# A change to a kernel

A Trainium2 kernel in raw Bass. Each change is traced through the code before it is run; then its result is given, and at the end why.

## The inputs

From the reference program:

~~~python
kernel_name = 'mk_early_fusion_d1_tok_img512_r4_da2184'
~~~

The reference program's inputs, by name, type and shape:

~~~text
x: float32 [16, 3, 224, 224]
txt: float32 [16, 128, 128]
L0_tok_W: float32 [128, 2352]
L0_tok_b: float32 [128]
L0_tok_class_token: float32 [1, 128]
L0_tok_pos_embed: float32 [65, 128]
L0_attn_Wqk: float32 [128, 256]
L0_attn_bqk: float32 [256]
L0_attn_lepe_w: float32 [128, 1, 3]
L0_attn_lepe_b: float32 [128]
L0_ffn_gate_w: float32 [8, 128]
L0_ffn_biases: float32 [8]
L0_ffn_w1: float32 [8, 128, 256]
L0_ffn_w3: float32 [8, 128, 256]
L0_ffn_w2: float32 [8, 256, 128]
L0_ffn_sw1: float32 [128, 256]
L0_ffn_sw3: float32 [128, 256]
L0_ffn_sw2: float32 [256, 128]
~~~

## The kernel

This version passes the check below. Parts that the changes do not touch are left out, as marked.

~~~python
import numpy as np
import concourse.bass as bass
from concourse import mybir
from contextlib import ExitStack
F32 = mybir.dt.float32
F32R = mybir.dt.float32r
BF16 = mybir.dt.bfloat16
I32 = mybir.dt.int32
U32 = mybir.dt.uint32
ALU = mybir.AluOpType
ACT = mybir.ActivationFunctionType
AX = mybir.AxisListType
P = 128
B, CH, IMG, GRID = 16, 3, 224, 8
PATCH = IMG // GRID
IN_D = CH * PATCH * PATCH
KB = IN_D // P
KR = IN_D - KB * P
D = 128
NP_, NT = GRID * GRID, 128
SEQ = 1 + NP_ + NT
NTOK = B * SEQ
H, HD = 8, 16
G = B // 2
LN_EPS, Z_EPS = 1e-5, 1e-6
E, HID = 8, 256
J = 3 * G + 1
CLS = J - 1
NID = J * P
CAP = 3328
TILES = (2 * NTOK - E) // P + E
ROW = D + 1
BIG = 1 << 20
U = 8
SLOTS = 2
FIRST = [(0, 4), (4, 9), (9, 14), (14, KB)]
FIRST_AT = {a: i for i, (a, _) in enumerate(FIRST)}
assert TILES % U == 0 and U % SLOTS == 0 and CAP >= NTOK + P and CAP % 256 == 0
C_ID, C_TRI, C_MASK = 0, P, 2 * P
C_COS = 3 * P
C_SIN = C_COS + 2 * HD
C_CHOICE = C_SIN + 2 * HD
C_RANK = C_CHOICE + E
C_BASE = C_RANK + E
C_ONES = C_BASE + E
C_HALF = C_ONES + E
C_SPLIT = C_HALF + 6
C_VALID = C_SPLIT + 4
C_BUF = C_VALID + 1
C_TILE = C_BUF + U
NCONST = C_TILE + 2
def constants():
# ... lines 53 to 55 left out
    head = np.arange(P) // HD
    c[:, C_MASK:C_MASK + P] = (head[:, None] == head[None, :]) / SEQ
    inv = 1.0 / 10000.0 ** (np.arange(0, HD, 2, dtype=np.float32) / HD)
    freq = np.outer(np.arange(SEQ, dtype=np.float32), inv).astype(np.float32)
# ... lines 60 to 75 left out
    c[:, C_TILE + 1] = P * np.arange(P)
    return c
def destinations():
    flat = np.arange(J)[None, :, None] * P + np.arange(P)[:, None, None]
    ids = flat + np.arange(2)[None, None, :] * NID
    return np.concatenate([ids.reshape(P, 2 * J), np.full((P, 1), BIG)], 1).astype(np.int32)
def build(nc, patches, txt, w_tok, cls, pos, wqk, bqk, small, gate_b,
          w1, w3, w2, sw1, sw3, sw2, consts, dests, out):
    xs_dram = nc.dram_tensor("xs_dram", [E * CAP + P, ROW], F32).ap()
    y_dram = nc.dram_tensor("y_dram", [2 * NID, D], F32).ap()
    ctx = ExitStack()
    with ctx:
        def sb(name, shape, dt=F32):
            return ctx.enter_context(nc.sbuf_tensor(name, shape, dt))
        def pb(name):
            return ctx.enter_context(nc.psum_tensor(name, [P, 512], F32))
        def sem(name):
            return ctx.enter_context(nc.semaphore(name))
        def sems(name, n):
            return [sem(f"{name}{i}") for i in range(n)]
        cst = sb("cst", [P, NCONST])
        ident, mask = cst[:, C_ID:C_ID + P], cst[:, C_MASK:C_MASK + P]
        dest_sb = sb("dest_sb", [P, 2 * J + 1], I32)
        wt = sb("wt", [P, KB, D])
        wt_rest = sb("wt_rest", [KR + 1, D])
        cols = sb("cols", [P, 4 + E])
        gate_sb = cols[:, 4:4 + E]
        posb = sb("posb", [P, D])
        cls_in = sb("cls_in", [B, 2, D])
        wqk_sb = sb("wqk_sb", [P, 2 * D])
        bq_in = sb("bq_in", [4, 2 * D])
        bq_part = sb("bq_part", [4, 2, 2 * D])
        bq_h = sb("bq_h", [4, 3, 2 * D], BF16)
        bq_sel = sb("bq_sel", [4, 2, 2 * D])
        bq = sb("bq", [4, 2 * D], BF16)
        gateb_sb = sb("gateb_sb", [P, E])
        tri_b = sb("tri_b", [P, P], BF16)
        ones_b = sb("ones_b", [P, P], BF16)
        base_b = sb("base_b", [1, 4, E], BF16)
        cosx = sb("cosx", [P, 3, 2 * D])
        sinx = sb("sinx", [P, 3, 2 * D])
        w13 = sb("w13", [P, E, 2 * HID])
        w2_sb = sb("w2_sb", [P, E, 2, D])
        sw13 = sb("sw13", [P, 2 * HID])
        sw2_sb = sb("sw2_sb", [P, 2, D])
        xp_both = sb("xp_both", [P, 2, KB, P])
        xp = [xp_both[:, i] for i in range(2)]
        xr = [sb(f"xr{i}", [KR + 16, P]) for i in range(2)]
        hrow = sb("hrow", [P, J, D])
        st1, st2 = sb("st1", [P, J, 6]), sb("st2", [P, J, 6])
        mv1, mv2 = sb("mv1", [P, J, 2]), sb("mv2", [P, J, 2])
        lv1, lv2 = sb("lv1", [P, J]), sb("lv2", [P, J])
        rs1, rs2 = sb("rs1", [P, J]), sb("rs2", [P, J])
        nm1, nm2 = sb("nm1", [P, J]), sb("nm2", [P, J])
        xrow = [sb(f"xrow{i}", [P, 3, D]) for i in range(2)]
        xm = [sb(f"xm{i}", [P, 2, D]) for i in range(2)]
        xT = [sb(f"xT{i}", [P, 2 * SEQ]) for i in range(2)]
        att = sb("att", [P, 5, 3, 2 * D])
        ex, ft, cc, ss, rr = (att[:, i, :, :] for i in range(5))
# ... lines 135 to 150 left out
        bank = [pb(f"bank{i}") for i in range(8)]
        GATE_AT, PLACE_AT, TOTAL_AT = 400, 440, 480
# ... lines 153 to 193 left out
        hmT = [att[:, 2, u, :].rearrange("p (m t) -> p m t", m=2) for u in range(2)]
        ys = [att[:, 3:5].rearrange("p a t c -> p (a t c)")[:, D * u:D * u + D] for u in range(U)]
        goal = [sb(f"goal{u}", [P, ROW - D]) for u in range(U)]
        y_rows = xd[:].rearrange("p j k r -> p (j k r)")[:, 0:2 * J * D].rearrange("p (k j d) -> p k j d", k=2, d=D)
        YC = 6
        CHUNKS = [(a, min(a + YC, J)) for a in range(0, J, YC)]
        FINISHED = (0, 1, 2, 4, 3)
# ... lines 201 to 205 left out
        chain = sem("chain")
        small_set, bq_done = sem("small_set"), sem("bq_done")
        cls_dve, cls_act, cls_pe = sem("cls_dve"), sem("cls_act"), sem("cls_pe")
        C_STAT, C_NM, C_FT, C_KVC = 1, 2, 3, 4
        C_LV, C_RS, C_ROW, C_COL, C_EX, C_SET = 1, 2, 3, 6, 7, 10
        C_ROWT, C_QK, C_QKT, C_KV = 1, 2, 3, 4
# ... lines 212 to 217 left out
        qka_done, qkb_done, exa_done, exb_done, fta_done, ftb_done = (
            sem(n) for n in ("qka_done", "qkb_done", "exa_done", "exb_done", "fta_done", "ftb_done"))
# ... lines 220 to 242 left out
        y_sent = sems("y_sent", U)
# ... lines 244 to 246 left out
        def after(eng, s, value):
            if not isinstance(value, int) or value > 0:
                eng.wait_ge(s, value)
        def tiles_of(g):
            return list(range(3 * g, 3 * g + 3)) + ([CLS] if g == G - 1 else [])
        def rows_of(j):
            return B if j == CLS else P
        def text_cols(ap, at, b):
            return ap[:, at:at + 2 * NT].rearrange("p (t b) -> p t b", b=2)[:, :, b]
        def texts_of(ap, first, end):
            return ap[:, 3 * first:3 * end].rearrange("p (g t) -> p g t", t=3)[:, :, 1:3]
        def of_batch(ap, b):
            return ap.rearrange("p (t b) -> p t b", b=2)[:, :, b]
        def up_banks(c, m):
            return [(5, 7), (2, 1), (4, 0)][(2 * c + m + (2 if c > EARLY else 0)) % 3]
        SH = G + 1
        EARLY = 6
        def hidden_of(c, m):
            return xrow[m][:].rearrange("p t d -> p (t d)") if c == EARLY else sh_h[m]
        def weighed_by_act(c):
            a, b = CHUNKS[c]
            return a if a == CLS else (a + b) // 2 if b == CLS else b
        def shared_cols(c):
            return (384 * c, 384) if c < G else (CLS * P, B)
        def slot(u, back):
            return (u - back) % SLOTS
        def turns(n, u, back):
            k = (u - back) // SLOTS + 1
            return n * (U // SLOTS) + k
        def exists(n, u, back):
            return 0 <= U * n + u - back < TILES
        def expert_steps(eng, step, depth):
            for t in range(TILES + depth):
                step(t // U, t % U)
        def out_views(c):
            a, b = CHUNKS[c]
            if a == CLS:
                return [(out.rearrange("(b s) d -> b s d", s=SEQ)[:, 0, :], hrow[0:B, CLS, :])]
            g0, g1 = a // 3, b // 3
            o = out.rearrange("(g b s) d -> s b g d", b=2, s=SEQ)
            h = hrow[:, a:b, :].rearrange("p (g t) d -> p t g d", t=3)
            views = [(o[1 + NP_:SEQ, i, g0:g1, :], h[:, 1 + i]) for i in range(2)]
            return views + [(o[1:1 + NP_, :, g, :], hrow[:, 3 * g, :]) for g in range(g0, g1)]
        @block.sync
        def _(sp):
            w_of_block = w_tok[0:KB * P, :].rearrange("(q k) h -> q k h", k=KB)
            def patches_of(g):
                return patches[g * IN_D:g * IN_D + KB * P, :].rearrange("(q k) t -> q k t", k=KB)
# ... lines 295 to 318 left out
            def loaded_values(name, ap, n, low, high):
                regs = [sp.alloc_register(f"{name}{i}") for i in range(n)]
                sp.reg_load(regs, ap)
                return [sp.snap(r, donate=True, min_val=low, max_val=high) for r in regs]
# ... lines 323 to 334 left out
            def tiles_needed(k):
                return [sp.value_load(tab_n[0:1, k, u:u + 1], min_val=16, max_val=16 * (TILES // U)) for u in range(U)]
# ... lines 337 to 346 left out
            for k in range(2):
                for u in range(U):
                    sp.wait_ge(y_sent[u], needed[k][u])
                for c, (a, b) in enumerate(CHUNKS):
                    rows = rows_of(a)
# ... lines 352 to 358 left out
            for u in range(U):
                sp.wait_ge(y_sent[u], 16 * (TILES // U))
            sp.wait_ge(out_sent, 16 * sum(len(out_views(c)) for c in range(len(CHUNKS))))
        @block.scalar
        def _(act):
            A = nc.scalar.activation
            act.dma_start(cls_in[:, 0, :], cls[:, :].broadcast_to([B, D])).then_inc(s_cls, 16)
            act.dma_start(cls_in[:, 1, :], pos[0:1, :].broadcast_to([B, D])).then_inc(s_cls, 16)
            act.dma_start(cst[:], consts[:, :]).then_inc(s_cst, 16)
            act.dma_start(wqk_sb[:], wqk[:, :]).then_inc(s_wqk, 16)
            act.dma_start(bq_in[:], bqk[:, :].broadcast_to([4, 2 * D])).then_inc(s_bq, 16)
            act.dma_start(posb[:], pos[1:1 + P, :]).then_inc(s_pos, 16)
# ... lines 371 to 375 left out
            def inverse_log(g):
                act.wait_ge(den_done, g + 1)
                A(zl[:], bank[0 if g == G - 1 else 5][:, 0:2 * SEQ], ACT.Ln, bias=Z_EPS).then_inc(zl_done, 1)
            def inverse(g):
                act.wait_ge(zl_done, g + 1)
                after(act, ot_done, g)
                A(zr[:], zl[:], ACT.Exp, scale=-1.0).then_inc(zr_done, 1)
            def columns2(g):
                act.wait_ge(x2_turned, g + 1)
                nc.scalar.copy(x2T[:, 3 * P * g:3 * P * g + 3 * P], bank[6][:, 0:3 * P]).then_inc(x2T_done, 1)
            def columns1(g):
                act.wait_ge(xt_turned, g + 1)
                after(act, hl_done, g - 1)
                nc.scalar.copy(xT[g % 2][:, 2:2 * SEQ], bank[2][:, 0:2 * (SEQ - 1)]).then_inc(xT_done, 1)
            def scores(g):
                act.wait_ge(gate_done, g + 1)
                nc.scalar.copy(sc[:, 3 * g:3 * g + 3, :], bank[6][:, GATE_AT:GATE_AT + 3 * E].rearrange(
                    "p (j e) -> p j e", e=E)).then_inc(sc_done, 1)
            def exps_most(g):
                act.wait_ge(qka_done, g + 1)
                after(act, ftb_done, g)
                A(ex[:, 0:2, :], bank[0][:].rearrange("p (t c) -> p t c", t=2), ACT.Exp, bias=-1.0).then_inc(exa_done, 1)
            def exps_rest(g):
                act.wait_ge(qkb_done, g + 1)
                A(ex[:, 2, :], bank[1][:, 0:2 * D], ACT.Exp, bias=-1.0).then_inc(exb_done, 1)
            def centre_tap(g):
                act.wait_ge(xT_done, g + 1)
                after(act, s_done, g - 1)
                A(hl[g % 2][:], xT[g % 2][:], ACT.Identity, bias=cols[:, 3:4], scale=cols[:, 1:2]).then_inc(lc_done, 1)
            def queries(g):
                act.wait_ge(qT_done, g + 1)
                after(act, num_done, g)
                nc.scalar.copy(qq[:, 0, 1:SEQ, :].rearrange("p t b -> p (t b)"), bank[2][:, 0:2 * (SEQ - 1)]).then_inc(qc_done, 1)
            def turned_queries(g):
                act.wait_ge(qrT_done, g + 1)
                after(act, num_done, g)
                nc.scalar.copy(qq[:, 1, 1:SEQ, :].rearrange("p t b -> p (t b)"), bank[3][:, 0:2 * (SEQ - 1)]).then_inc(qrc_done, 1)
            def rstd1(g):
                act.wait_ge(st1_done, g + 1)
                at = slice(3 * g, 3 * g + 1)
                A(lv1[:, at], mv1[:, at, 1], ACT.Ln, bias=LN_EPS).then_inc(lv1_done, 1)
                act.wait_ge(lv1_done, g + 1)
                A(rs1[:, at], lv1[:, at], ACT.Exp, scale=-0.5).then_inc(rs1_done, 1)
            def rstd_texts(turn, first, end):
                act.wait_ge(stx_done, end)
                A(texts_of(lv1, first, end), texts_of(mv1[:, :, 1], first, end), ACT.Ln, bias=LN_EPS).then_inc(lvx_done, 1)
                act.wait_ge(lvx_done, turn)
                A(texts_of(rs1, first, end), texts_of(lv1, first, end), ACT.Exp, scale=-0.5).then_inc(rsx_done, 1)
            def rstd2(g):
                act.wait_ge(st2_done, g + 1)
                at = slice(3 * g, 3 * g + 3)
                A(lv2[:, at], mv2[:, at, 1], ACT.Ln, bias=LN_EPS).then_inc(lv2_done, 1)
                act.wait_ge(lv2_done, g + 1)
                A(rs2[:, at], lv2[:, at], ACT.Exp, scale=-0.5).then_inc(rs2_done, 1)
            def key_sums(g):
                act.wait_ge(kst_done, g + 1)
                for b in range(2):
                    last = A(ksm[:, b, :], mask, ACT.Copy, scale=kst[:, b:b + 1])
                last.then_inc(ksm_done, 1)
            def row1(g, t):
                j = 3 * g + t
                return A(xrow[g % 2][:, t, :], hrow[:, j, :], ACT.Identity, bias=nm1[:, j:j + 1], scale=rs1[:, j:j + 1])
            def norm_texts(g):
                act.wait_ge(nmx_done, min(g, 2) + 1)
                after(act, kv_done, g - 1)
                row1(g, 1)
                row1(g, 2).then_inc(xtext_done, 1)
            def norm_patches(g):
                act.wait_ge(nm1_done, g + 1)
                after(act, kv_done, g - 1)
                row1(g, 0).then_inc(xrow_done, 1)
            def by_turns(g):
                act.wait_ge(xrow_done, g + 1)
                after(act, kv_done, g - 1)
                for b in range(2):
                    last = A(xm[g % 2][:, b, :], xrow[g % 2][:, 0, :], ACT.Copy, scale=cst[:, C_HALF + b:C_HALF + b + 1])
                last.then_inc(xm_done, 1)
            def norm2(g):
                act.wait_ge(nm2_done, g + 1)
                for j in range(3 * g, 3 * g + 3):
                    last = A(xd[:, j, :, 0:D], hrow[:, j, :].rearrange("p (o d) -> p o d", o=1).broadcast_to([P, 2, D]),
                             ACT.Identity, bias=nm2[:, j:j + 1], scale=rs2[:, j:j + 1])
                last.then_inc(x2_done, 1)
# ... lines 459 to 466 left out
            for i in range(2):
                nc.scalar.copy(xT[i][:, 0:2], bank[6][:, 0:2]).then_inc(cls_act, 1)
            act.wait_ge(cls_pe, C_QK)
            A(ex_c[:], bank[1][0:B, 0:2 * D], ACT.Exp, bias=-1.0).then_inc(cls_act, 1)
            act.wait_ge(s_cols, 32)
            def round_w13(e):
                part = slice(e * 2 * HID, (e + 1) * 2 * HID)
                nc.scalar.copy(w13_h[:, part], w13_flat[:, part]).then_inc(wh_done, 1)
# ... lines 475 to 514 left out
            def shared_silu(c, m):
                n = shared_cols(c)[1]
                act.wait_ge(sh_up, 2 * c + m + 1)
                after(act, sh_mul, 2 * c - 1 + m)
                A(sh_s[m][:, 0:n], bank[up_banks(c, m)[0]][:, 0:n], ACT.Silu).then_inc(sh_act, 1)
# ... lines 520 to 585 left out
            def gate(n, u):
                at, q = slot(u, 0), u % 2
                act.wait_ge(up_done[at], turns(n, u, 0))
                after(act, hm_done[slot(u, 2)], turns(n, u, 2))
                A(hs[q][:], bank[2 + q][:, 0:HID], ACT.Silu).then_inc(silu_done[at], 1)
            def turned(n, u):
                at, q = slot(u, 1), (u - 1) % 2
                act.wait_ge(th_done[at], turns(n, u, 1))
                after(act, dn_done[slot(u, 3)], turns(n, u, 3))
                nc.scalar.copy(hmT[q][:], bank[4 + q][:, 0:HID].rearrange("p (m t) -> p m t", m=2)).then_inc(hmT_done[at], 1)
            def result(n, u):
                at, q, buf = slot(u, 2), u % 2, (u - 2) % U
                act.wait_ge(dn_done[at], turns(n, u, 2))
                after(act, y_sent[buf], 16 * (n - 1 if u < 2 else n))
                nc.scalar.copy(ys[buf][:], bank[6 + q][:, 0:D]).then_inc(ys_done[at], 1)
            def act_step(n, u):
                if exists(n, u, 0):
                    gate(n, u)
                if exists(n, u, 1):
                    turned(n, u)
                if exists(n, u, 2):
                    result(n, u)
            expert_steps(act, act_step, 2)
            def second_results(c):
                a = CHUNKS[c][0]
                act.wait_ge(y_loaded[1][c], 16)
                for j in range(a, weighed_by_act(c)):
                    last = A(y_rows[:, 1, j, :], y_rows[:, 1, j, :], ACT.Copy, scale=weight[:, 1, j:j + 1])
                last.then_inc(scaled, 1)
# ... lines 615 to 628 left out
        def _(pool):
            for i in range(2):
                nc.gpsimd.memset(xr[i][:], 1.0).then_inc(ones_set, 1)
            nc.gpsimd.memset(pad, 0.0).then_inc(pad_set, 1)
            pool.wait_ge(s_cst, 16)
            for table, at in ((cosx, C_COS), (sinx, C_SIN)):
                for t in range(3):
                    src = cst[:, at + HD * min(t, 1):at + HD * min(t, 1) + HD]
                    nc.gpsimd.tensor_copy(table[:, t, :].rearrange("p (h d) -> p h d", d=HD),
                                          src.rearrange("p (h d) -> p h d", h=1).broadcast_to([P, 2 * H, HD])
                                          ).then_inc(turns_set, 1)
            pool.wait_ge(s_ids, 16)
            pool.wait_ge(pad_set, 1)
            nc.gpsimd.tensor_copy(pad[:, D:D + 1].bitcast(I32), dest_sb[:, 2 * J:2 * J + 1]).then_inc(pad_set, 1)
            nc.gpsimd.tensor_copy(xd[:, :, :, D:D + 1].bitcast(I32),
                                  dest_sb[:, 0:2 * J].rearrange("p (j k o) -> p j k o", k=2, o=1)
                                  ).then_inc(ids_ready, 1)
            pool.wait_ge(ids_ready, 1)
            for g in range(G):
                pool.wait_ge(pos_done, g + 1)
                pool.wait_ge(x2_done, g + 2 if g == G - 1 else g + 1)
                if g == G - 1:
                    pool.wait_ge(twice_done, len(tiles_of(g)))
                for j in tiles_of(g):
                    rows = rows_of(j)
                    for k in range(2):
                        nc.gpsimd.indirect_dma_start(
                            out=xs_dram[:, :], out_offset=bass.IndirectOffsetOnAxis(ap=pos_i[0:rows, j, k:k + 1], axis=0),
                            in_=xd[0:rows, j, k, :], in_offset=None).then_inc(scattered, 16)
            bound_reg = pool.alloc_register("bound")
            pool.reg_mov(bound_reg, 2 * NID - 1)
            bound = pool.snap(bound_reg)
            for t in range(TILES):
                u = t % U
                pool.wait_ge(ys_done[t % SLOTS], t // SLOTS + 1)
                nc.gpsimd.indirect_dma_start(
                    out=y_dram[:, :],
                    out_offset=bass.IndirectOffsetOnAxis(ap=goal[u][:, 0:1].bitcast(I32), axis=0),
                    in_=ys[u][:], in_offset=None, bounds_check=bound, oob_is_err=False).then_inc(y_sent[u], 16)
        @block.vector
        def _(dve):
            V = nc.vector
            steps = [0]
            def then(ins):
                steps[0] += 1
                ins.then_inc(chain, 1)
                dve.wait_ge(chain, steps[0])
            def tile_stats(st, mv, tiles, s, seen):
                for j in tiles:
                    V.bn_stats(st[0:rows_of(j), j, :], hrow[0:rows_of(j), j, :]).then_inc(s, 1)
                seen[0] += len(tiles)
                dve.wait_ge(s, seen[0])
                for j in tiles:
                    last = V.bn_aggr(mv[0:rows_of(j), j, :], st[0:rows_of(j), j, :])
                return last
            seen1, seen2 = [0], [0]
            def less_mean(nm, mv, rs, rows, at):
                return V.scalar_tensor_tensor(out=nm[0:rows, at], in0=mv[0:rows, at, 0], scalar=-1.0, in1=rs[0:rows, at],
                                              op0=ALU.mult, op1=ALU.mult)
            def text_stats(g):
                dve.wait_ge(txt_loaded[min(g, 2)], 32 if g >= 2 else 16)
                tile_stats(st1, mv1, [3 * g + 1, 3 * g + 2], bs1, seen1).then_inc(stx_done, 1)
            def mean_texts(turn, first, end):
                dve.wait_ge(rsx_done, turn)
                V.scalar_tensor_tensor(out=texts_of(nm1, first, end), in0=texts_of(mv1[:, :, 0], first, end), scalar=-1.0,
                                       in1=texts_of(rs1, first, end), op0=ALU.mult, op1=ALU.mult).then_inc(nmx_done, 1)
            def patch_rows(g):
                dve.wait_ge(tok_done, g + 1)
                V.tensor_tensor(hrow[:, 3 * g, :], bank[3 if g == 1 else 7][:, 0:D], posb[:], ALU.mult).then_inc(hp_done, 1)
            def patch_stats(g):
                dve.wait_ge(hp_done, g + 1)
                tile_stats(st1, mv1, [3 * g], bs1, seen1).then_inc(st1_done, 1)
            def mean1(g):
                dve.wait_ge(rs1_done, g + 1)
                less_mean(nm1, mv1, rs1, P, slice(3 * g, 3 * g + 1)).then_inc(nm1_done, 1)
            def mean2(g):
                dve.wait_ge(rs2_done, g + 1)
                less_mean(nm2, mv2, rs2, P, slice(3 * g, 3 * g + 3)).then_inc(nm2_done, 1)
            def elu_most(g):
                dve.wait_ge(exa_done, g + 1)
                after(dve, ks_done, g)
                V.scalar_tensor_tensor(out=ft[:, 0:2, :], in0=ex[:, 0:2, :], scalar=1.0,
                                       in1=bank[0][:].rearrange("p (t c) -> p t c", t=2),
                                       op0=ALU.min, op1=ALU.max).then_inc(fta_done, 1)
            def elu_rest(g):
                dve.wait_ge(exb_done, g + 1)
                V.scalar_tensor_tensor(out=ft[:, 2, :], in0=ex[:, 2, :], scalar=1.0, in1=bank[1][:, 0:2 * D],
                                       op0=ALU.min, op1=ALU.max).then_inc(ftb_done, 1)
            def turn_parts(g):
                dve.wait_ge(fta_done, g + 1)
                dve.wait_ge(ftb_done, g + 1)
                f = ft[:].rearrange("p t (h a e) -> p (t h) a e", a=2, e=HD // 2)
                V.tensor_tensor(ss[:].rearrange("p t (h a e) -> p (t h) a e", a=2, e=HD // 2), f[:, :, ::-1, :],
                                sinx[:].rearrange("p t (h a e) -> p (t h) a e", a=2, e=HD // 2), ALU.mult)
                V.tensor_tensor(cc[:], ft[:], cosx[:], ALU.mult).then_inc(cs_done, 1)
            def turn(g):
                dve.wait_ge(cs_done, g + 1)
                after(dve, kv_done, g)
                after(dve, qrT_done, g)
                V.tensor_tensor(rr[:], cc[:], ss[:], ALU.add).then_inc(rr_done, 1)
            def heads(g):
                dve.wait_ge(kv_done, g + 1)
                after(dve, num_done, g)
                after(dve, ksm_done, g)
                V.tensor_tensor(kst[:], bank[4][:, 2 * D:2 * D + 2], kc[:].broadcast_to([P, 2]), ALU.add).then_inc(kst_done, 1)
                V.tensor_tensor(kvt[:], bank[4][:, 0:2 * D].rearrange("p (b c) -> p b c", b=2),
                                mask.rearrange("p (o c) -> p o c", o=1).broadcast_to([P, 2, D]), ALU.mult).then_inc(kvt_done, 1)
                dve.wait_ge(kvt_done, g + 1)
                V.tensor_tensor(kvm[:], kvt[:], kv_c[:].rearrange("p (o c) -> p o c", o=1).broadcast_to([P, 2, D]),
                                ALU.add).then_inc(kvm_done, 1)
            def tap_before(g):
                x, y, n = xT[g % 2], hl[g % 2], 2 * (SEQ - 1)
                dve.wait_ge(lc_done, g + 1)
                V.scalar_tensor_tensor(out=y[:, 2:2 + n], in0=x[:, 0:n], scalar=cols[:, 0:1], in1=y[:, 2:2 + n],
                                       op0=ALU.mult, op1=ALU.add).then_inc(tap_done, 1)
            def tap_behind(g):
                x, y, n = xT[g % 2], hl[g % 2], 2 * (SEQ - 1)
                dve.wait_ge(tap_done, g + 1)
                V.scalar_tensor_tensor(out=y[:, 0:n], in0=x[:, 2:2 + n], scalar=cols[:, 2:3], in1=y[:, 0:n],
                                       op0=ALU.mult, op1=ALU.add).then_inc(hl_done, 1)
            def attended(g):
                dve.wait_ge(zr_done, g + 1)
                dve.wait_ge(num_done, g + 1)
                V.tensor_tensor(ot[:], bank[4][:, 0:2 * SEQ], zr[:], ALU.mult).then_inc(ot_done, 1)
            def mixed(g):
                dve.wait_ge(ot_done, g + 1)
                dve.wait_ge(hl_done, g + 1)
                V.tensor_tensor(s_all[:, g, :], ot[:], hl[g % 2][:], ALU.add).then_inc(s_done, 1)
            def second_rows(g):
                dve.wait_ge(sr_done, g + 1)
                at = slice(3 * g, 3 * g + 3)
                V.tensor_tensor(hrow[:, at, :], bank[3][:, 0:3 * D].rearrange("p (t d) -> p t d", t=3), hrow[:, at, :],
                                ALU.add).then_inc(h2_done, 1)
            def second_stats(g):
                dve.wait_ge(h2_done, g + 1)
                tile_stats(st2, mv2, [3 * g, 3 * g + 1, 3 * g + 2], bs2, seen2).then_inc(st2_done, 1)
            def raw_best(g):
                for j in tiles_of(g):
                    V.max(raw8[:, j, :], sc[:, j, :]).then_inc(raw_done, 1)
            def choices(g):
# ... lines 769 to 785 left out
                if g == G - 1:
                    then(V.tensor_scalar(pick[:, CLS], pick[:, CLS], cst[:, C_VALID:C_VALID + 1], None, ALU.mult))
                then(V.tensor_tensor(bc[g][:, 1:1 + n, :], pick[:, a:b, 0, :], pick[:, a:b, 1, :], ALU.add))
                after_this = total[:] if g == G - 1 else bc[g + 1][:, 0, :]
# ... lines 790 to 793 left out
            def positions(g):
# ... lines 795 to 797 left out
                V.tensor_tensor(prod[:, a:b], pick[:, a:b],
                                bank[6][:, PLACE_AT:PLACE_AT + n * E].rearrange("p (j k e) -> p j k e", k=1, e=E)
                                .broadcast_to([P, n, 2, E]), ALU.mult).then_inc(pr_done, 1)
                dve.wait_ge(pr_done, g + 1)
                V.tensor_reduce(pos_2[:, a:b, :], prod[:, a:b], AX.X, ALU.add).then_inc(slots_done, 1)
                dve.wait_ge(slots_done, g + 1)
                with nc.allow_low_precision(reason="whole numbers below 2 ** 24"):
                    V.tensor_reduce(pos_i[:, a:b, 0], pos_2[:, a:b, :], AX.X, ALU.min)
                    V.tensor_reduce(pos_i[:, a:b, 1], pos_2[:, a:b, :], AX.X, ALU.max).then_inc(pos_done, 1)
            dve.wait_ge(s_cls, 32)
            then(V.tensor_tensor(hrow[0:B, CLS, :], cls_in[:, 0, :], cls_in[:, 1, :], ALU.mult))
            tile_stats(st1, mv1, [CLS], bs1, seen1).then_inc(cls_dve, 1)
            V.memset(sc[:], 0.0).then_inc(small_set, 1)
            V.memset(ones_b[:], 1.0).then_inc(small_set, 1)
            dve.wait_ge(cls_act, C_RS)
            dve.wait_ge(cls_dve, C_STAT)
            less_mean(nm1, mv1, rs1, B, slice(CLS, J)).then_inc(cls_dve, 1)
            dve.wait_ge(s_bq, 16)
            dve.wait_ge(s_cst, 16)
            split = cst[0:4, C_SPLIT:C_SPLIT + 4]
            then(V.tensor_copy(bq_h[:, 0, :], bq_in[:]))
            then(V.tensor_tensor(bq_part[:, 0, :], bq_in[:], bq_h[:, 0, :], ALU.subtract))
            then(V.tensor_copy(bq_h[:, 1, :], bq_part[:, 0, :]))
            then(V.tensor_tensor(bq_part[:, 1, :], bq_part[:, 0, :], bq_h[:, 1, :], ALU.subtract))
            then(V.tensor_copy(bq_h[:, 2, :], bq_part[:, 1, :]))
            then(V.tensor_scalar(bq_sel[:, 0, :], bq_h[:, 0, :], split[:, 0:1], split[:, 3:4], ALU.mult, ALU.add))
            then(V.scalar_tensor_tensor(out=bq_sel[:, 1, :], in0=bq_h[:, 1, :], scalar=split[:, 1:2], in1=bq_sel[:, 0, :],
                                        op0=ALU.mult, op1=ALU.add))
            V.scalar_tensor_tensor(out=bq[:], in0=bq_h[:, 2, :], scalar=split[:, 2:3], in1=bq_sel[:, 1, :],
                                   op0=ALU.mult, op1=ALU.add).then_inc(bq_done, 1)
            V.tensor_copy(tri_b[:], cst[:, C_TRI:C_TRI + P]).then_inc(small_set, 1)
            V.tensor_copy(base_b[:], cst[0:1, C_BASE:C_BASE + E].rearrange("p (o e) -> p o e", o=1)
                          .broadcast_to([1, 4, E])).then_inc(small_set, 1)
            text_stats(0)
            dve.wait_ge(cls_act, C_EX)
            V.scalar_tensor_tensor(out=ft_c[:], in0=ex_c[:], scalar=1.0, in1=bank[1][0:B, 0:2 * D],
                                   op0=ALU.min, op1=ALU.max).then_inc(cls_dve, 1)
            mean_texts(1, 0, 1)
            dve.wait_ge(s_pos, 16)
            patch_rows(0)
            patch_stats(0)
            dve.wait_ge(cls_pe, C_KV)
            V.tensor_tensor(kv_c[:], bank[5][:, 0:D], mask, ALU.mult).then_inc(cls_dve, 1)
            mean1(0)
            text_stats(1)
            dve.wait_ge(turns_set, 6)
            dve.wait_ge(s_cols, 32)
            dve.wait_ge(cls_act, C_SET)
            dve.wait_ge(cls_dve, C_KVC)
            dve.wait_ge(small_set, 4)
            for i in range(G - 1):
                if i >= 1:
                    mean1(i)
                    heads(i - 1)
# ... lines 852 to 883 left out
            def shared_mul(c, m):
                n = shared_cols(c)[1]
                dve.wait_ge(sh_act, 2 * c + m + 1)
                if m == 0 and c != EARLY:
                    after(dve, sh_down, c - 1 if c == EARLY + 1 else c)
                V.tensor_tensor(hidden_of(c, m)[:, 0:n], sh_s[m][:, 0:n], bank[up_banks(c, m)[1]][:, 0:n], ALU.mult
                                ).then_inc(sh_mul, 1)
            def shared_add(c):
                dve.wait_ge(sh_down, c + 1)
                if c < G:
                    V.tensor_tensor(hrow[:, 3 * c:3 * c + 3, :], bank[3][:, 0:3 * D].rearrange("p (t d) -> p t d", t=3),
                                    hrow[:, 3 * c:3 * c + 3, :], ALU.add).then_inc(sh_add, 1)
                else:
                    V.tensor_tensor(hrow[0:B, CLS, :], bank[3][0:B, 0:D], hrow[0:B, CLS, :], ALU.add).then_inc(sh_add, 1)
            def remainder_w13(e):
                dve.wait_ge(wh_done, e + 1)
                part = slice(e * 2 * HID, (e + 1) * 2 * HID)
                V.tensor_tensor(w13_l[:, part], w13_flat[:, part], w13_h[:, part], ALU.subtract).then_inc(wl_done, 1)
# ... lines 902 to 996 left out
            then(V.tensor_scalar(tab_n[:], tab_n[:], 3, None, ALU.arith_shift_right))
            V.tensor_scalar(tab_n[:], tab_n[:], 4, None, ALU.logical_shift_left).then_inc(tab_done, 1)
            shared_add(5)
            def weights(step):
# ... lines 1001 to 1009 left out
                if step == 6:
                    for k in range(2):
                        last = V.tensor_tensor(weight[:, k, :], sg[:, k, :], mx[:], ALU.mult)
                    last.then_inc(weight_done, 1)
            def untransposed(n, u):
                q = u % 2
                dve.wait_ge(tx_done[slot(u, 0)], turns(n, u, 0))
                after(dve, up_done[slot(u, 2)], turns(n, u, 2))
                V.tensor_copy(xsT_h[q][:], bank[q][:, 0:P]).then_inc(xh_done, 1)
                dve.wait_ge(xh_done, U * n + u + 1)
                V.tensor_tensor(xsT_l[q][:], bank[q][:, 0:P], xsT_h[q][:], ALU.subtract
                                ).then_inc(xsT_done[slot(u, 0)], 1)
            def gated(n, u):
                at, q, buf = slot(u, 2), u % 2, (u - 2) % U
                after(dve, y_sent[buf], 16 * (n - 1 if u < 2 else n))
                V.tensor_copy(goal[buf][:], xs[buf][:, D:ROW])
                dve.wait_ge(silu_done[at], turns(n, u, 2))
                after(dve, th_done[slot(u, 4)], turns(n, u, 4))
                V.tensor_tensor(hm[q][:], hs[q][:], bank[2 + q][:, HID:2 * HID], ALU.mult).then_inc(hm_done[at], 1)
            def dve_step(n, u):
                if exists(n, u, 0):
                    untransposed(n, u)
                if exists(n, u, 2):
                    gated(n, u)
                if n == 0:
                    weights(u)
            expert_steps(dve, dve_step, 2)
            def first_results(c):
                a, b = CHUNKS[c]
                rows = rows_of(a)
                dve.wait_ge(y_loaded[0][c], 16)
                for j in range(a, b):
                    last = V.scalar_tensor_tensor(
                        out=hrow[0:rows, j, :], in0=y_rows[0:rows, 0, j, :], scalar=weight[0:rows, 0, j:j + 1],
                        in1=hrow[0:rows, j, :], op0=ALU.mult, op1=ALU.add)
                last.then_inc(fin_first, 1)
            def all_results(c):
# ... lines 1047 to 1051 left out
                for j in range(m, b):
                    last = V.scalar_tensor_tensor(
                        out=hrow[0:rows, j, :], in0=y_rows[0:rows, 1, j, :], scalar=weight[0:rows, 1, j:j + 1],
                        in1=hrow[0:rows, j, :], op0=ALU.mult, op1=ALU.add)
                if m > a:
                    dve.wait_ge(scaled, c + 1)
# ... lines 1058 to 1080 left out
            all_results(3)
        @block.tensor
        def _(pe):
            M, T = nc.tensor.matmul, nc.tensor.transpose
            def tokens(g, part):
                p = g % 2
                first, end = ((0, 5), (5, 10), (10, 15), (15, KB + 1))[part]
                ps = bank[3 if g == 1 else 7]
                if first == 0:
                    after(pe, hp_done, 0 if g == 1 else g)
                    after(pe, x_loaded[p], 32 * (g // 2 + p))
                for k in range(first, min(end, KB)):
                    if g == 0 and k in FIRST_AT:
                        pe.wait_ge(first_loaded[FIRST_AT[k]], 32)
                    M(ps[:, 0:D], xp[p][:, k, :], wt[:, k, :], start=(k == 0), stop=False)
                if end > KB:
                    if g == 0:
                        pe.wait_ge(s_wtok, 32)
                    M(ps[:, 0:D], xr[p][0:KR + 1, :], wt_rest[:], start=False, stop=True).then_inc(tok_done, 1)
            def turn_rows(g):
                pe.wait_ge(xrow_done, g + 1)
                pe.wait_ge(xtext_done, g + 1)
                after(pe, qc_done, g)
                feature_rows(bank[2], xrow[g % 2]).then_inc(xt_turned, 1)
            def project_tile(ps, lhs):
                M(ps, ones_b[0:4, :], bq[:], start=True, stop=False)
                return M(ps, lhs, wqk_sb[:], start=False, stop=True)
            def project_most(g):
                x = xT[g % 2]
                pe.wait_ge(xT_done, g + 1)
                after(pe, fta_done, g)
                project_tile(bank[0][:, 0:2 * D], x[:, 2:2 + P])
                project_tile(bank[0][:, 2 * D:4 * D], text_cols(x, 2 + P, 0)).then_inc(qka_done, 1)
            def project_rest(g):
                after(pe, ftb_done, g)
                project_tile(bank[1][:, 0:2 * D], text_cols(xT[g % 2], 2 + P, 1)).then_inc(qkb_done, 1)
            def mixed_rows(g):
                pe.wait_ge(s_done, g + 1)
                pe.wait_ge(qrc_done, g + 1)
                T(bank[3][:, 0:P], s_all[:, g, 2:2 + P], ident)
                for b in range(2):
                    last = T(bank[3][:, P * (1 + b):P * (2 + b)], text_cols(s_all[:, g, :], 2 + P, b), ident)
                last.then_inc(sr_done, 1)
            def mixed_cls():
                pe.wait_ge(s_done, G + 1)
                pe.wait_ge(h2_done, G)
                T(bank[3][0:B, 3 * P:4 * P], s_col[:], ident).then_inc(sr_done, 1)
            def feature_rows(ps, src):
                T(ps[:, 0:P], src[:, 0, 0:D], ident)
                for b in range(2):
                    last = T(text_cols(ps, P, b), src[:, 1 + b, 0:D], ident)
                return last
            def turn_queries(g):
                pe.wait_ge(fta_done, g + 1)
                pe.wait_ge(ftb_done, g + 1)
                pe.wait_ge(xT_done, g + 1)
                feature_rows(bank[2], ft).then_inc(qT_done, 1)
                after(pe, ot_done, g)
                for t in range(3):
                    last = M(bank[4][:, 2 * D:2 * D + 2], ft[:, t, D:2 * D], cst[:, C_HALF + 2 * t:C_HALF + 2 * t + 2],
                             start=(t == 0), stop=(t == 2))
                last.then_inc(ks_done, 1)
            def turn_turned(g):
                after(pe, h2_done, g)
                if g == 0:
                    pe.wait_ge(hp_done, 2)
                feature_rows(bank[3], rr).then_inc(qrT_done, 1)
            def sums(g):
                pe.wait_ge(rr_done, g + 1)
                pe.wait_ge(xm_done, g + 1)
                after(pe, ot_done, g)
                M(bank[4][:, 0:2 * D], rr[:, 0, D:2 * D], xm[g % 2][:].rearrange("p b d -> p (b d)"), start=True, stop=False)
                for b in range(2):
                    last = M(bank[4][:, D * b:D * b + D], rr[:, 1 + b, D:2 * D], xrow[g % 2][:, 1 + b, :],
                             start=False, stop=(b == 1))
                last.then_inc(kv_done, 1)
            def attend(g):
# ... lines 1158 to 1162 left out
                for b in range(2):
                    last = M(of_batch(den[:, 0:2 * SEQ], b), ksm[:, b, :], qq[:, 0, :, b], start=True, stop=True)
                last.then_inc(den_done, 1)
                pe.wait_ge(qrc_done, g + 1)
                for b in range(2):
                    last = M(of_batch(bank[4][:, 0:2 * SEQ], b), kvm[:, b, :], qq[:, 1, :, b], start=True, stop=True)
                last.then_inc(num_done, 1)
            def turn_second(g):
                pe.wait_ge(x2_done, g + 2 if g == G - 1 else g + 1)
                after(pe, pr_done, g)
                for t, j in enumerate(tiles_of(g)):
                    rows = rows_of(j)
                    last = T(bank[6][:, P * t:P * t + rows], xd[0:rows, j, 0, 0:D], ident[0:rows, 0:rows])
                last.then_inc(x2_turned, 1)
            def gate(g):
                pe.wait_ge(x2T_done, g + 1)
                for t, j in enumerate(tiles_of(g)):
                    rows = rows_of(j)
                    last = M(bank[6][0:rows, GATE_AT + E * t:GATE_AT + E * t + E], x2T[:, P * j:P * j + rows], gate_sb,
                             start=True, stop=True)
                last.then_inc(gate_done, 1)
            def place(g):
                n = len(tiles_of(g))
                pe.wait_ge(both_done, g + 1)
                ps = bank[6][:, PLACE_AT:PLACE_AT + n * E]
                M(ps, tri_b[:], bc[g][:, 1:1 + n, :], start=True, stop=False)
                M(ps, ones_b[0:1, :], base_b[:, 0:n, :], start=False, stop=False)
                if g > 0:
                    M(ps, ones_b[:], bc[g][:, 0:1, :].broadcast_to([P, n, E]), start=False, stop=False)
                for t in range(n - 1):
                    last = M(bank[6][:, PLACE_AT + (t + 1) * E:PLACE_AT + n * E], ones_b[:],
                             bc[g][:, 1 + t:2 + t, :].broadcast_to([P, n - 1 - t, E]), start=False, stop=(t == n - 2))
                if g == G - 1:
                    last = M(bank[6][:, TOTAL_AT:TOTAL_AT + E], ones_b[:], total[:], start=True, stop=True)
                last.then_inc(place_done, 1)
            pe.wait_ge(s_cst, 16)
            pe.wait_ge(cls_act, C_ROW)
            T(bank[6][:, 0:B], xcls[:], ident[0:B, 0:B]).then_inc(cls_pe, 1)
            tokens(0, 0)
            tokens(0, 1)
            pe.wait_ge(small_set, 2)
            pe.wait_ge(s_wqk, 16)
            pe.wait_ge(bq_done, 1)
            pe.wait_ge(cls_act, C_COL)
            M(bank[1][0:B, 0:2 * D], ones_b[0:4, 0:B], bq[:], start=True, stop=False)
            M(bank[1][0:B, 0:2 * D], xclsT[:], wqk_sb[:], start=False, stop=True).then_inc(cls_pe, 1)
            tokens(0, 2)
            tokens(0, 3)
            pe.wait_ge(cls_dve, C_FT)
            for i in range(2):
                last = T(bank[6][:, 32 * (1 + i):32 * (1 + i) + B], ft_c[:, D * i:D * i + D], ident[0:B, 0:B])
            last.then_inc(cls_pe, 1)
            M(bank[5][:, 0:D], ft_c[0:1, D:2 * D], xcls[0:1, :], start=True, stop=True).then_inc(cls_pe, 1)
            pe.wait_ge(small_set, 4)
            tokens(1, 0)
            turn_rows(0)
            tokens(1, 1)
            project_most(0)
            project_rest(0)
            tokens(1, 2)
            tokens(1, 3)
            for i in range(1, G - 1):
                if i > 1:
                    tokens(i, 3)
                turn_queries(i - 1)
                if i >= 2:
                    turn_second(i - 2)
                sums(i - 1)
                turn_turned(i - 1)
# ... lines 1232 to 1246 left out
            def shared_up(c, m):
# ... lines 1248 to 1253 left out
                if c == 0 and m == 1:
                    pe.wait_ge(ftb_done, G)
                if c == 1 and m == 0:
                    pe.wait_ge(ot_done, G)
                x = x2T[:, at:at + n]
                M(bank[second][:, 0:n], sw13[:, HID + P * m:HID + P * m + P], x, start=True, stop=True)
                if c == 0 and m == 1:
                    pe.wait_ge(qc_done, G)
                M(bank[first][:, 0:n], sw13[:, P * m:P * m + P], x, start=True, stop=True).then_inc(sh_up, 1)
            def shared_down(c):
                n = shared_cols(c)[1]
                after(pe, sh_add, c)
                if c == 0:
                    pe.wait_ge(h2_done, G + 1)
                pe.wait_ge(sh_mul, 2 * c + 2)
                for t in range(max(n // P, 1)):
                    rows = min(n, P)
                    for m in range(2):
                        last = M(bank[3][0:rows, D * t:D * t + D], hidden_of(c, m)[:, P * t:P * t + rows], sw2_sb[:, m, :],
                                 start=(m == 0), stop=(m == 1))
                last.then_inc(sh_down, 1)
# ... lines 1275 to 1327 left out
            def expert_at(n, u, back):
                t = U * n + u - back
                return pe.snap(at_regs[t // U % 2][t % U], min_val=0, max_val=(E - 1) * 2 * D)
            def transposed(n, u):
                q = u % 2
                if u == 0:
                    pe.reg_load(at_regs[n % 2], tab_e[0:1, U * n:U * n + U])
                pe.wait_ge(xs_loaded[u], 16 * n + 16)
                T(bank[q][:, 0:P], xs[u][:, 0:D], ident).then_inc(tx_done[slot(u, 0)], 1)
            def up(n, u):
                at, q = slot(u, 2), u % 2
                first = expert_at(n, u, 2)
                pe.wait_ge(xsT_done[at], turns(n, u, 2))
                if U * n + u - 2 == 1:
                    pe.wait_ge(sh_add, EARLY)
                terms = [(xsT_h, w13_h), (xsT_h, w13_l), (xsT_l, w13_h)]
                for i, (x, w) in enumerate(terms):
                    last = M(bank[2 + q][:, 0:2 * HID], x[q][:], w[:, bass.ds(first * 2, 2 * HID)],
                             start=(i == 0), stop=(i == 2))
                last.then_inc(up_done[at], 1)
            def hidden(n, u):
                at, q = slot(u, 3), (u - 1) % 2
                pe.wait_ge(hm_done[at], turns(n, u, 3))
                for m in range(2):
                    last = T(bank[4 + q][:, P * m:P * m + P], hm[q][:, P * m:P * m + P], ident)
                last.then_inc(th_done[at], 1)
            def down(n, u):
                at, q = slot(u, 4), u % 2
                w = w2_sb[:].rearrange("p e k d -> p (e k d)")
                first = expert_at(n, u, 4)
                pe.wait_ge(hmT_done[at], turns(n, u, 4))
                after(pe, ys_done[slot(u, 6)], turns(n, u, 6))
                for m in range(2):
                    last = M(bank[6 + q][:, 0:D], hmT[q][:, m, :], w[:, bass.ds(first + m * D, D)],
                             start=(m == 0), stop=(m == 1))
                last.then_inc(dn_done[at], 1)
            def pe_step(n, u):
                if exists(n, u, 2):
                    up(n, u)
                if exists(n, u, 0):
                    transposed(n, u)
                if exists(n, u, 3):
                    hidden(n, u)
                if exists(n, u, 4):
                    down(n, u)
# ... lines 1373 to 1383 left out
_OUT = (NTOK, D)
def kernel(x, txt, L0_tok_W, L0_tok_b, L0_tok_class_token, L0_tok_pos_embed, L0_attn_Wqk, L0_attn_bqk,
# ... lines 1386 to 1410 left out
    args = [nc.dram_tensor(k, a.shape, mybir.dt.from_np(a.dtype), kind="ExternalInput").ap()
            for k, a in arrays.items()]
    args.append(nc.dram_tensor("out_tokens", _OUT, F32, kind="ExternalOutput").ap())
# ... lines 1414 to 1417 left out
~~~

## The check

Each version is built for the chip and then run in the instruction-level simulator with its race detector on. The run must end, and the outputs must be finite and agree with the reference within bounds. A version can fail by a data race, a semaphore race, a deadlock, NaN or inf, wrong values, a read of memory that it has not written, or a refusal by the build. The simulator fills memory that was never written with NaN and refuses most reads of bytes that still belong to an earlier tile. The race detector takes semaphore waits and drains, with what follows from them, as order. Queue order serves between TensorE's matmuls and transposes, except in the row-tile case below; on another engine it does not order a compute instruction's write after an earlier compute instruction's read, whatever the distance. It also counts as data races, when nothing orders them, two engines on one PSUM bank and 32-partition quadrant, reads included; two matmuls from different row tiles of one tiling mode into one bank and quadrant; and two Pool instructions in which different Q7 cores both read or both write the same 16 partitions, the cores being counted from each operand's start partition. A wait on an engine's compute instruction covers its earlier compute instructions. Most reads of SBUF or PSUM bytes last written under another tensor's name are refused, padding included.

## Change 1, to the kernel above

~~~diff
--- before.py
+++ after.py
@@ -664,7 +664,7 @@
                 nc.gpsimd.indirect_dma_start(
                     out=y_dram[:, :],
                     out_offset=bass.IndirectOffsetOnAxis(ap=goal[u][:, 0:1].bitcast(I32), axis=0),
-                    in_=ys[u][:], in_offset=None, bounds_check=bound, oob_is_err=False).then_inc(y_sent[u], 16)
+                    in_=ys[u][:], in_offset=None, bounds_check=bound, oob_is_err=False, compute_op=ALU.add).then_inc(y_sent[u], 16)
         @block.vector
         def _(dve):
             V = nc.vector
~~~

### Trace

1. There is one hunk, in the gpsimd block. The indirect scatter from `ys[u]` to `y_dram`, one per expert tile, gains `compute_op=ALU.add`. Its offsets `goal[u]`, its bound `2 * NID - 1`, its source and its increment `y_sent[u]` by 16 stay as they were. The destination turns from write-only into read, add, write.

2. Sizes. NTOK = 16 * 193 = 3088. J = 3 * 8 + 1 = 25, so NID = 25 * 128 = 3200 and `y_dram` is [6400, 128] fp32. TILES = (6176 - 8) // 128 + 8 = 48 + 8 = 56, hence 7 rounds of U = 8. `bound` is 6399. The 56 scatters all take this form.

3. Is an accumulating DMA legal here? The Trainium skill's DMA page allows accumulate during DMA only when it is issued from GpSimd. This one is on `nc.gpsimd`. Both sides are fp32: `ys` is a slice of `att`, declared with `sb` and its default F32, and `y_dram` is F32. No PSUM operand is involved. The form gives no ground for a refusal.

4. Do the counts change? Tile 0 waits `ys_done[0] >= 1`, tile 1 waits `ys_done[1] >= 1`, tile 27 (u = 3) waits `ys_done[1] >= 14`, and tile 55 (u = 7) waits `ys_done[1] >= 28`. Each still adds 16 to `y_sent[u]`, ending at 16 * 7 = 112, which is what sync waits for with `16 * (TILES // U)`. The waits of `result` and `gated` on `y_sent[buf]` meet the same values: at n = 1, u = 2 the buffer is 0 and the wait is 16. No deadlock arises from this.

5. Do two accumulates meet on one row? `destinations()` gives `flat + k * NID` with flat = j * 128 + p, so every (p, j, k) has its own id: 0 to 3199 for k = 0 and 3200 to 6399 for k = 1. These ids travel in column D of `xd` through `xs_dram` into `goal`. Padding carries BIG = 1048576, above 6399, and `oob_is_err=False` skips it. Each in-range row is therefore meant to be named by one tile, so duplicate indices within a DMA do not arise from the printed code. How `xs` is filled for padding is in left-out lines; the printed id scheme shows no repeat.

6. Is the new read ordered against the loads of `y_dram`? Sync waits `y_sent[u]` to `needed[k][u]` before loading chunks, and the accumulate's write is over when that semaphore gets its full 16. The added read of a row happens inside the same DMA, before its write. A later DMA touches other rows by step 5. The unordered pairs of scatters, such as tiles 0 and 1, have disjoint rows, so the new reads add no overlapping pair.

7. What does the new read find? The accumulate takes the old row of `y_dram` and adds `ys`. The tensor is created by `nc.dram_tensor("y_dram", [2 * NID, D], F32)` without a kind of input and with no initial data. In the printed code its only writers are these 56 scatters. The gpsimd block is printed whole from its memsets on: they fill `xr` and `pad`, and none reaches `y_dram`. Parts of the sync, scalar and other streams are left out and are not guessed at; a plain overwriting scatter had no need for a zeroed destination.

8. By step 5 each row is first touched by its one accumulate. Trip 0: for a real token in tile 0, the row becomes old content + `ys[0]`, where the old content was never written and the simulator holds NaN there. NaN plus a finite value is NaN. Tile 27 and tile 55 do the same for their real rows.

9. Where does the NaN go? Sync loads these rows into `y_rows`. `first_results` computes `hrow = y_rows * weight + hrow`, and `second_results` scales `y_rows[:, 1]`. Even a small weight keeps NaN. `out_views` names `hrow` as the source of the output, so practically every output token is NaN. Could the run be stopped earlier as a read of unwritten memory? The fill with NaN is likely how such a read of the untouched bytes of `y_dram` shows itself.

10. Weighing: queue form, counts and row ordering hold. The fault, met on every schedule, is the accumulate onto never-written DRAM rows, whose NaN passes into `hrow` and the output. The forecast is NaN, with a report as an unwritten read the nearest alternative.

Verdict before the run: it produces NaN or inf (chance of passing: 4 in 100).

### Result

The version produced NaN or inf.

~~~text
NonfiniteError: y_dram has 98304 nan elements, 100%
~~~

## Trying a fix

Steps 7 and 8 found it: the added `compute_op=ALU.add` reads `y_dram` rows that nothing wrote. The message's 98304 elements equal 128 * YC * D, one chunk of six tiles. A repair must zero all 6400 rows before the first scatter.

~~~diff
--- before.py
+++ after.py
@@ -205,4 +205,5 @@
         ones_set, turns_set, pad_set, ids_ready = sem("ones_set"), sem("turns_set"), sem("pad_set"), sem("ids_ready")
         chain = sem("chain")
+        y_zeroed = sem("y_zeroed")
         small_set, bq_done = sem("small_set"), sem("bq_done")
         cls_dve, cls_act, cls_pe = sem("cls_dve"), sem("cls_act"), sem("cls_pe")
@@ -640,4 +641,7 @@
             pool.wait_ge(s_ids, 16)
             pool.wait_ge(pad_set, 1)
+            for i in range(2 * J):
+                nc.gpsimd.dma_start(y_dram[P * i:P * i + P, :], pad[:, 0:D]).then_inc(y_zeroed, 16)
+            pool.wait_ge(y_zeroed, 16 * 2 * J)
             nc.gpsimd.tensor_copy(pad[:, D:D + 1].bitcast(I32), dest_sb[:, 2 * J:2 * J + 1]).then_inc(pad_set, 1)
             nc.gpsimd.tensor_copy(xd[:, :, :, D:D + 1].bitcast(I32),
~~~

Fifty DMAs write zeros to all 6400 rows, and Pool waits for 800 before any scatter, so each accumulate adds to zero. The wait also precedes the second `pad_set` increment, so likely no reuse of `pad` overtakes the fill. It waits on no later stage, so no cycle arises. Risks are the left-out definition of `pad`, one more semaphore, and a race on the accumulates that the NaN hid; these weigh little. Chance of passing: 86 in 100.

The patched version passed the check.

The pass confirms that zeroed rows cure the fault with the accumulate kept; the patched version was not run on a chip. The cause says a repair "must zero all 6400 rows", but `rows_of` leaves 16 rows in the class tile, so the rows that receive adds number 2 * 3088 = 6176. Pool gives up starting its index copies while the fill runs. The reasoning on reuse of `pad` guesses at left-out lines, as its "likely" admits.

## Why change 1 failed

The deciding rule comes from the check and the code: an accumulate needs an initialised destination, since it reads each row before it writes it. Before the change, the plain scatter wrote each addressed row without reading it. A chip would be harmed too: the Trainium skill's DMA page says that an accumulate reads its destination, so whatever the DRAM held enters the result. This version was not run on a chip.

The trace in hindsight. The forecast was right, and by the real cause; steps 7 and 8 decided it. Step 9's path to the outputs was not reached, since the message already reports `y_dram` itself. Steps 5 and 7 leaned on left-out lines, for the loading of `xs` and for any filling of `y_dram`, and said so. The message settles that the part of `y_dram` which was read, likely the first chunk, was not initialised, and that the fill shows as NaN and not as a refused read. It also shows that the build accepted the accumulate, as step 3 expected. The pass of the patched version, which keeps the accumulate, bears out steps 4 to 6: neither the counts nor the added reads brought a deadlock or a race.

To carry over. When a DMA that overwrites becomes one that accumulates, find who initialised every destination row before its first add. Unique indices and correct semaphores do not replace that.
